# A change to a kernel

A Trainium2 kernel in raw Bass. Each change is traced through the code before it is run; then its result is given, and at the end why.

## The inputs

From the reference program:

~~~python
kernel_name = 'mk_xattn_ffn_d1_seqx_r8_46d9ff'
~~~

The reference program's inputs, by name, type and shape:

~~~text
x: float32 [64, 64, 128]
ctx_2048: float32 [64, 64, 256]
mask_BxS2_fk1: float32 [64, 64]
L0_xattn_W_src: float32 [256, 256]
L0_xattn_b_src: float32 [256]
L0_xattn_W_tgt: float32 [128, 128]
L0_xattn_b_tgt: float32 [128]
L0_xattn_W_out: float32 [128, 256]
L0_xattn_b_out: float32 [128]
L0_ffn_w_gate: float32 [352, 128]
L0_ffn_w_up: float32 [352, 128]
L0_ffn_w_down: float32 [128, 352]
~~~

## The kernel

This version passes the check below. Parts that the changes do not touch are left out, as marked.

~~~python
from contextlib import ExitStack
import concourse.bass as bass
from concourse import mybir
F32 = mybir.dt.float32
BF16 = mybir.dt.bfloat16
ALU = mybir.AluOpType
ACT = mybir.ActivationFunctionType
AX = mybir.AxisListType
P = 128
B, S, D = 64, 64, 128
C = 256
I = 352
H, HD = 8, 16
BLK = 16
TILES = 4
GT = TILES * P
NG = B * S // GT
NT = NG * TILES
PAIRS = H // 2
IP = 384
NB_X, NB_H = D // BLK, I // BLK
WP = 88
WR = I // WP
WBLK = 2 * WR * NB_X
WALL = WBLK + IP // BLK
UNITS = NT // 2
LAG = 6
EPS = 1e-5
BIG = 1e30
FLOOR = 1.0 + 2.0 ** -20
MAGIC = 2.0 ** 22
SIXTH_UP = (1.0 + 2.0 ** -22) / 6.0
TINY, TINY_UP = 1e-12, 1e-12 * (1.0 + 2.0 ** -22)
def on(g):
    return 0 <= g < NG
# ... lines 36 to 43 left out
def xattn_ffn(nc, x, ctxT, mask_pairs, mask_rows, WsT, bkvq, WtT, WoT, bo, wg, wu, wd, out):
    with ExitStack() as ctx:
        def sb(name, shape, dt=F32):
            return ctx.enter_context(nc.sbuf_tensor(name, shape, dt))
        def sem(name):
            return ctx.enter_context(nc.semaphore(name))
        ident = sb("ident", [P, P])
# ... lines 51 to 72 left out
        nm2, ve2, rs2 = (sb(n, [P, NT]) for n in ("nm2", "ve2", "rs2"))
        cT = [sb(f"cT{s}", [P, 2, GT]) for s in range(4)]
        xn = [sb(f"xn{s}", [P, TILES, D]) for s in range(2)]
        xnT = [sb(f"xnT{s}", [P, GT]) for s in range(3)]
        q_m = [sb(f"q_m{s}", [P, GT]) for s in range(2)]
        k_bd = [sb(f"k_bd{s}", [P, 2, GT]) for s in range(2)]
        val = [sb(f"val{s}", [P, TILES, 2, PAIRS, 2 * HD]) for s in range(2)]
        mx = [sb(f"mx{p}", [P, TILES, 2], BF16) for p in range(PAIRS)]
        prob = [[sb(f"prob{s}{p}", [P, TILES, 2 * S]) for p in range(PAIRS)] for s in range(2)]
        probT = [sb(f"probT{p}", [P, TILES, P]) for p in range(PAIRS)]
        den = sb("den", [P, TILES, PAIRS, 2])
        rden = sb("rden", [P, TILES, PAIRS, 2])
        rden_bc = sb("rden_bc", [P, TILES, D])
        updU = sb("updU", [P, GT])
        updT = sb("updT", [P, GT])
        xn2 = sb("xn2", [P, TILES * NB_X, BLK])
        am2, sc2, up2, iv2 = (sb(n, [P, TILES * NB_X]) for n in ("am2", "sc2", "up2", "iv2"))
        y2, a2, u2, r2 = (sb(n, [P, TILES * NB_X, BLK]) for n in ("y2", "a2", "u2", "r2"))
        xqT = [sb(f"xqT{s}", [P, GT]) for s in range(2)]
        hh = [sb(f"hh{i}", [P, 2 * NB_H, BLK]) for i in range(2)]
# ... lines 93 to 100 left out
        sg = [mask_bc[:, 2 * GT + i * I:2 * GT + (i + 1) * I] for i in range(2)]
        uh = mask_bc[:, 2 * GT + 2 * I:2 * GT + 4 * I].rearrange("p (t i) -> p t i", t=2)
        y_out = [mask_bc[:, s * GT:(s + 1) * GT].rearrange("p (t d) -> p t d", t=TILES) for s in range(2)]
        wq_am, wq_nsc, wq_up, wq_iv = (sb(n, [P, WALL]) for n in ("wq_am", "wq_nsc", "wq_up", "wq_iv"))
        warm = sb("warm", [P, TILES])
        a_pair = ctx.enter_context(nc.psum_tensor("a_pair", [P, 2, 512], F32))
        bank = {i: ctx.enter_context(nc.psum_tensor(f"bank{i}", [P, 512], F32)) for i in (0, 1, 4, 5, 6, 7)}
        banks = [a_pair[:, i - 2, :] if i in (2, 3) else bank[i] for i in range(8)]
        s_bank, av_bank, o_bank, w0, w1 = banks[0:4], banks[4], banks[5], banks[6], banks[7]
        gu_bank, ah, d_bank, t_bank = (w0, w1, av_bank), a_pair[:, :, 0:I], o_bank, banks[0:2]
        last_av = banks[1]
        ld_x = [sem(f"ld_x{g}") for g in range(NG)]
        ld_c = [sem(f"ld_c{g}") for g in range(NG)]
        ld_m = [sem(f"ld_m{g}") for g in range(NG)]
        ld_ws, ld_wt, ld_b, ld_o, ld_fw, ld_mb = (sem(n) for n in ("ld_ws", "ld_wt", "ld_b", "ld_o", "ld_fw", "ld_mb"))
        out_d = [sem(f"out_d{s}") for s in range(2)]
        c_zero, c_id, c_sel, c_head, c_bk, mb_zero, v_zero, hq_zero, w_zero, nm_ok, bo_pe, bo_ok = (
            sem(n) for n in ("c_zero", "c_id", "c_sel", "c_head", "c_bk", "mb_zero", "v_zero", "hq_zero",
                             "w_zero", "nm_ok", "bo_pe", "bo_ok"))
        w_t, w_sb, wam_ok, wup_ok, wiv_ok, wy_ok, wa_ok, wu_ok, wr_ok, wq_ok = (
            sem(n) for n in ("w_t", "w_sb", "wam_ok", "wup_ok", "wiv_ok", "wy_ok", "wa_ok", "wu_ok", "wr_ok", "wq_ok"))
        stat1, aggr1, var1, nm1_ok, rstd1, nb1_ok, xn_ok, xb_ok = (
            sem(n) for n in ("stat1", "aggr1", "var1", "nm1_ok", "rstd1", "nb1_ok", "xn_ok", "xb_ok"))
        pe_xnT, pe_k, pe_q, pe_v, pe_s, pe_mm, pe_T, pe_av, pe_rd, pe_o = (
            sem(n) for n in ("pe_xnT", "pe_k", "pe_q", "pe_v", "pe_s", "pe_mm", "pe_T", "pe_av", "pe_rd", "pe_o"))
        xnT_ok, k_ok, qm_ok, v_ok, mx_ok, p_ok, sum_ok, rd_ok, rb_ok, pT_ok, av_ok, updT_ok, x2_ok = (
            sem(n) for n in ("xnT_ok", "k_ok", "qm_ok", "v_ok", "mx_ok", "p_ok", "sum_ok", "rd_ok", "rb_ok", "pT_ok",
                             "av_ok", "updT_ok", "x2_ok"))
        stat2, aggr2, var2, nm2_ok, rstd2, xn2_ok, am2_ok, sc2_ok, up2_ok, iv2_ok, y2_ok, a2_ok, u2_ok, r2_ok, xq_ok = (
            sem(n) for n in ("stat2", "aggr2", "var2", "nm2_ok", "rstd2", "xn2_ok", "am2_ok", "sc2_ok", "up2_ok",
                             "iv2_ok", "y2_ok", "a2_ok", "u2_ok", "r2_ok", "xq_ok"))
        pe_x0, x0_ok, pe_t, t_ok, pe_g, pe_u, pe_dn = (
            sem(n) for n in ("pe_x0", "x0_ok", "pe_t", "t_ok", "pe_g", "pe_u", "pe_dn"))
        sg_ok, h_ok, amh_ok, uph_ok, ivh_ok, sch_ok, yh_ok, ah_ok, uh_ok, rh_ok, hq_ok, yo_ok = (
# ... lines 135 to 140 left out
        def tiles(g):
            return slice(g * TILES, (g + 1) * TILES)
        def past(eng, semaphore, value):
            if value > 0:
                eng.wait_ge(semaphore, value)
# ... lines 146 to 148 left out
            def load_x(g):
                sp.dma_start(x_all[:, tiles(g), :], x_tiles[:, tiles(g), :]).then_inc(ld_x[g], 16)
            def load_c(g):
                past(sp, pe_v, g - 3)
                sp.dma_start(cT[g % 4][:, :, :], cT_halves[:, :, g * GT:(g + 1) * GT]).then_inc(ld_c[g], 16)
            def load_m(g):
                t = slice(g * GT, (g + 1) * GT)
                sp.dma_start(mask_bc[:, t], mask_rows[:, t].to_broadcast([P, GT])).then_inc(ld_m[g], 16)
            def store(g):
                sp.wait_ge(yo_ok, g + 1)
                sp.dma_start(out_tiles[:, tiles(g), :], y_out[g % 2][:, :, :]).then_inc(out_d[g % 2], 16)
# ... lines 160 to 189 left out
        def _(pool):
            def rstd1_of(g):
                pool.wait_ge(aggr1, g + 1)
                nc.gpsimd.tensor_scalar(ve1[:, tiles(g)], mv1[:, tiles(g), 1], EPS, 1.0, ALU.add, ALU.mult).then_inc(var1, 1)
                nc.gpsimd.tensor_scalar(nm1[:, tiles(g)], mv1[:, tiles(g), 0], -1.0, 0.0, ALU.mult, ALU.add).then_inc(nm1_ok, 1)
                pool.wait_ge(var1, g + 1)
                nc.gpsimd.tensor_tensor(rs1[:, tiles(g)], ve1[:, tiles(g)], minus_half[:, :], ALU.pow).then_inc(rstd1, 1)
                pool.wait_ge(rstd1, g + 1)
                pool.wait_ge(nm1_ok, g + 1)
                nc.gpsimd.tensor_tensor(nb1[:, tiles(g)], nm1[:, tiles(g)], rs1[:, tiles(g)], ALU.mult).then_inc(nb1_ok, 1)
            def rstd2_of(g):
                pool.wait_ge(aggr2, g + 1)
                nc.gpsimd.tensor_scalar(ve2[:, tiles(g)], mv2[:, tiles(g), 1], EPS, 1.0, ALU.add, ALU.mult).then_inc(var2, 1)
                nc.gpsimd.tensor_scalar(nm2[:, tiles(g)], mv2[:, tiles(g), 0], -1.0, 0.0, ALU.mult, ALU.add).then_inc(nm2_ok, 1)
                pool.wait_ge(var2, g + 1)
                nc.gpsimd.tensor_tensor(rs2[:, tiles(g)], ve2[:, tiles(g)], minus_half[:, :], ALU.pow).then_inc(rstd2, 1)
            def xn2_of(g):
                pool.wait_ge(rstd2, g + 1)
                pool.wait_ge(nm2_ok, g + 1)
                pool.wait_ge(x2_ok, g + 1)
                past(pool, am2_ok, g)
                past(pool, y2_ok, g)
                for j in range(TILES):
                    n = g * TILES + j
                    last = nc.gpsimd.tensor_scalar(xn2[:, j * NB_X:(j + 1) * NB_X, :].rearrange("p n k -> p (n k)"),
                                                   x_all[:, n, :], nm2[:, n:n + 1], rs2[:, n:n + 1], ALU.add, ALU.mult)
                last.then_inc(xn2_ok, 1)
            def scales2_of(g):
                pool.wait_ge(am2_ok, g + 1)
                past(pool, iv2_ok, g)
                nc.gpsimd.tensor_scalar(up2[:, :], am2[:, :], SIXTH_UP, TINY_UP, ALU.mult, ALU.max).then_inc(up2_ok, 1)
                past(pool, xq_ok, g)
                nc.gpsimd.tensor_scalar(sc2[:, :], am2[:, :], -1.0 / 6.0, -TINY, ALU.mult, ALU.min).then_inc(sc2_ok, 1)
            def add_bias(g):
                pool.wait_ge(bo_ok, 1)
                pool.wait_ge(xn_ok, g + 1)
                xs = x_all[:, tiles(g), :]
                nc.gpsimd.tensor_tensor(xs, xs, b_out[:, :, :].to_broadcast([P, TILES, D]), ALU.add).then_inc(xb_ok, 1)
            def expand_reciprocals(g):
                pool.wait_ge(rd_ok, g + 1)
                past(pool, pe_rd, g)
                nc.gpsimd.tensor_copy(rden_bc[:, :, :].rearrange("r j (h d) -> r (j h) d", d=HD),
                                      rden[:, :, :, :].rearrange("r j p e -> r (j p e)").unsqueeze(2).to_broadcast(
                                          [P, TILES * H, HD])).then_inc(rb_ok, 1)
            def y_of(g):
                pool.wait_ge(iv2_ok, g + 1)
                past(pool, r2_ok, g)
                nc.gpsimd.tensor_tensor(y2[:, :, :], xn2[:, :, :],
                                        iv2[:, :].unsqueeze(2).to_broadcast([P, TILES * NB_X, BLK]),
                                        ALU.mult).then_inc(y2_ok, 1)
            def xq_of(g):
                pool.wait_ge(r2_ok, g + 1)
                pool.wait_ge(sc2_ok, g + 1)
                nc.gpsimd.tensor_tensor(xq_all[:, tiles(g), :].rearrange("p t (n k) -> p (t n) k", k=BLK),
                                        r2[:, :, :],
                                        sc2[:, :].unsqueeze(2).to_broadcast([P, TILES * NB_X, BLK]),
                                        ALU.mult).then_inc(xq_ok, 1)
            nc.gpsimd.memset(ident[:, :], 0.0).then_inc(c_zero, 1)
            nc.gpsimd.memset(neg_ident[:, :], 0.0).then_inc(c_zero, 1)
            nc.gpsimd.memset(sel[:, :, :], 0.0).then_inc(c_zero, 1)
            nc.gpsimd.memset(minus_half[:, :], -0.5).then_inc(c_zero, 1)
            pool.wait_ge(c_zero, 4)
            nc.gpsimd.affine_select(out=ident[:, :], in_=ident[:, :], compare_op=ALU.not_equal, fill=1.0,
                                    base=0, pattern=[[-1, P]], channel_multiplier=1).then_inc(c_id, 1)
            nc.gpsimd.affine_select(out=neg_ident[:, :], in_=neg_ident[:, :], compare_op=ALU.not_equal, fill=-1.0,
                                    base=0, pattern=[[-1, P]], channel_multiplier=1).then_inc(c_id, 1)
            nc.gpsimd.affine_select(out=sel[0:2, :, :], in_=sel[0:2, :, :], compare_op=ALU.not_equal, fill=1.0,
                                    base=0, pattern=[[-1, 2], [0, S]], channel_multiplier=1).then_inc(c_id, 1)
            for s in range(2):
                nc.gpsimd.memset(val[s][:, :, :, :, :], 0.0).then_inc(v_zero, 1)
            rstd1_of(0)
            pool.wait_ge(ld_mb, 16 * PAIRS)
            pool.wait_ge(mb_zero, 1)
            nc.gpsimd.tensor_scalar(neg_mask[:, tiles(0), :], mask_b[:, tiles(0), :], BIG, -BIG,
                                    ALU.mult, ALU.add).then_inc(nm_ok, 1)
            rstd1_of(1)
            nc.gpsimd.tensor_scalar(neg_mask[:, TILES:, :], mask_b[:, TILES:, :], BIG, -BIG,
                                    ALU.mult, ALU.add).then_inc(nm_ok, 1)
            for i in range(2):
                nc.gpsimd.memset(hq[i][:, :, I:IP], 0.0).then_inc(hq_zero, 1)
            rstd1_of(2)
            add_bias(0)
            def attn_step(k):
                g1, g3, g4, g5 = k, k - 2, k - 3, k - 4
                if on(g3):
                    expand_reciprocals(g3)
                if on(g4):
                    rstd2_of(g4)
                    xn2_of(g4)
                if on(g5):
                    xq_of(g5)
                if on(g4):
                    scales2_of(g4)
                if on(g1) and g1 > 0:
                    add_bias(g1)
                if k == 2:
                    pool.wait_ge(wiv_ok, 1)
                    nc.gpsimd.tensor_tensor(wq_y[:, :, :], w_all[:, :, :],
                                            wq_iv[:, :].unsqueeze(2).to_broadcast([P, WALL, BLK]),
                                            ALU.mult).then_inc(wy_ok, 1)
                if k == 4:
                    pool.wait_ge(wr_ok, 1)
                    nc.gpsimd.tensor_tensor(w_all[:, :, :], wq_u[:, :, :],
                                            wq_nsc[:, :].unsqueeze(2).to_broadcast([P, WALL, BLK]),
                                            ALU.mult).then_inc(wq_ok, 1)
                if on(g4):
                    y_of(g4)
                if on(g1 + 3):
                    rstd1_of(g1 + 3)
            for k in range(NG + 1):
                attn_step(k)
            expand_reciprocals(NG - 1)
            rstd2_of(NG - 2)
            xn2_of(NG - 2)
            def y_unit(u):
                i = u % 2
                pool.wait_ge(ivh_ok, u + 1)
                pool.wait_ge(h_ok, 2 * u + 2)
                past(pool, rh_ok, u - 1)
                nc.gpsimd.tensor_tensor(yh[i][:, :, :], hh[i][:, :, :],
                                        ivh[i][:, :].unsqueeze(2).to_broadcast([P, 2 * NB_H, BLK]),
                                        ALU.mult).then_inc(yh_ok, 1)
            def h_scales(u):
                pool.wait_ge(amh_ok, u + 1)
                past(pool, hq_ok, u - 3)
                nc.gpsimd.tensor_scalar(sch[u % 4][:, :], amh[u % 2][:, :], -1.0 / 6.0, -TINY,
                                        ALU.mult, ALU.min).then_inc(sch_ok, 1)
# ... lines 317 to 346 left out
        def _(act):
            def normalise1(g):
                act.wait_ge(nb1_ok, g + 1)
                act.wait_ge(ld_x[g], 16)
                past(act, pe_xnT, g - 1)
                for j in range(TILES):
                    n = g * TILES + j
                    last = nc.scalar.activation(xn[g % 2][:, j, :], x_all[:, n, :], ACT.Identity,
                                                bias=nb1[:, n:n + 1], scale=rs1[:, n:n + 1])
                last.then_inc(xn_ok, 1)
            def v_evac(g):
                s = g % 2
                act.wait_ge(pe_v, g + 1)
                past(act, pe_av, g - 1)
                act.wait_ge(v_zero, 2)
                vp = w0[:, :].rearrange("r (t p e d) -> r t p e d", t=TILES, p=PAIRS, e=2)
                for b in range(2):
                    for e in range(2):
                        last = nc.scalar.copy(val[s][64 * e:64 * e + 64, :, b, :, HD * e:HD * (e + 1)],
                                              vp[64 * b:64 * b + 64, :, :, e, :])
                last.then_inc(v_ok, 1)
            def av_evac(g):
                act.wait_ge(pe_av, g + 1)
                past(act, updT_ok, g)
                nc.scalar.copy(updU[:, :], (av_bank if g < NG - 1 else last_av)[:, :]).then_inc(av_ok, 1)
            def xnT_evac(g):
                act.wait_ge(pe_xnT, g + 1)
                past(act, pe_o, g - 2)
                nc.scalar.copy(xnT[g % 3][:, :], w0[:, :]).then_inc(xnT_ok, 1)
            def k_evac(g, e):
                act.wait_ge(pe_k, g + 1)
                past(act, pe_s, g - 1)
                act.wait_ge(c_bk, 1)
                evac = nc.scalar.activation(k_bd[g % 2][:, e, :], w1[:, :], ACT.Identity,
                                            bias=bk_of[:, e:e + 1], scale=head_of[:, e:e + 1])
                evac.then_inc(k_ok, 1)
            def exp(g, p):
                n = g * PAIRS + p
                act.wait_ge(pe_mm, n + 1)
                past(act, pe_T, n + 1 - 2 * PAIRS)
                past(act, sum_ok, n + 1 - 2 * PAIRS)
                nc.scalar.activation(prob[g % 2][p][:, :, :].rearrange("p j c -> p (j c)"), s_bank[p][:, :], ACT.Exp,
                                     scale=float(HD) ** -0.5).then_inc(p_ok, 1)
            def probT_evac(g, p):
                act.wait_ge(pe_T, g * PAIRS + p + 1)
                past(act, pe_av, g)
                nc.scalar.copy(probT[p][:, :, :].rearrange("p j c -> p (j c)"), s_bank[p][:, :]).then_inc(pT_ok, 1)
            def y2_abs(g):
                act.wait_ge(y2_ok, g + 1)
                past(act, r2_ok, g)
                nc.scalar.activation(a2[:, :, :], y2[:, :, :], ACT.Abs, scale=MAGIC).then_inc(a2_ok, 1)
            def weight_evac(c):
                act.wait_ge(w_t, c + 1)
                if c < 2:
                    nc.scalar.copy(guT[:, c, :], av_bank[:, 0:I]).then_inc(w_sb, 1)
                else:
                    nc.scalar.copy(wdT[:, :, :].rearrange("p c n -> p (c n)"), av_bank[:, 0:IP]).then_inc(w_sb, 1)
            def x0_evac():
                act.wait_ge(pe_x0, 1)
                nc.scalar.copy(xqT[0][:, :], w1[:, :]).then_inc(x0_ok, 1)
            def silu(n):
                act.wait_ge(pe_g, n + 1)
                past(act, h_ok, n - 1)
                nc.scalar.activation(sg[n % 2][:, :], gu_bank[2 * n % 3][:, 0:I], ACT.Silu).then_inc(sg_ok, 1)
# ... lines 411 to 416 left out
            def attn_step(k):
                g1, g2, g3, g4 = k, k - 1, k - 2, k - 3
                if 0 <= k - 6 < 3:
                    weight_evac(k - 6)
                if on(g2):
                    v_evac(g2)
                if k == 0:
                    xnT_evac(0)
                    k_evac(0, 0)
                    k_evac(0, 1)
                    normalise1(1)
                if on(g1) and k > 1:
                    normalise1(g1)
                if on(g3):
                    av_evac(g3)
                if on(g1) and k > 0:
                    xnT_evac(g1)
                    k_evac(g1, 0)
                if k == NG:
                    x0_evac()
                if on(g2):
                    exp(g2, 0)
                    exp(g2, 1)
                    exp(g2, 2)
                    probT_evac(g2, 0)
                    exp(g2, 3)
                    if k == NG:
                        nc.scalar.activation(warm[:, :], minus_half[:, :], ACT.Silu)
                    probT_evac(g2, 1)
                    probT_evac(g2, 2)
                if on(g1) and k > 0:
                    k_evac(g1, 1)
                if on(g2):
                    probT_evac(g2, 3)
                if k == 2:
                    act.wait_ge(wy_ok, 1)
                    nc.scalar.activation(wq_a[:, :, :], wq_y[:, :, :], ACT.Abs, scale=MAGIC).then_inc(wa_ok, 1)
                if on(g4) and g4 < NG - 3:
                    y2_abs(g4)
            for k in range(NG + 1):
                attn_step(k)
            def h_abs(u):
                act.wait_ge(yh_ok, u + 1)
                past(act, rh_ok, u)
                nc.scalar.activation(ah, yh[u % 2][:, :, :].rearrange("p (t n) k -> p t (n k)", t=2), ACT.Abs,
                                     scale=MAGIC).then_inc(ah_ok, 1)
            def xqT_evac(g):
                place = t_place["x", g]
                act.wait_ge(pe_t, place + 1)
                past(act, pe_u, (g - 1) * TILES)
                nc.scalar.copy(xqT[g % 2][:, :], t_bank[place % 2][:, :]).then_inc(t_ok, 1)
            def hT_evac(n):
                place = t_place["h", n]
                act.wait_ge(pe_t, place + 1)
                past(act, pe_dn, n - 1)
                nc.scalar.copy(hT[n % 2][:, :, :].rearrange("p c t -> p (c t)"),
                               t_bank[place % 2][:, 0:IP]).then_inc(t_ok, 1)
            for m in range(NT + LAG + 1):
                if m < NT:
                    silu(m)
                if m == 0:
                    av_evac(NG - 1)
                if m % TILES == 1 and on(m // TILES + 1):
                    xqT_evac(m // TILES + 1)
                if m == 0:
                    y2_abs(NG - 3)
                if m == 3:
                    y2_abs(NG - 2)
# ... lines 485 to 491 left out
        def _(dve):
# ... lines 493 to 505 left out
            def stats1(g):
                dve.wait_ge(ld_x[g], 16)
                stats(g, st1, mv1, stat1, aggr1)
            def stats2(g):
                dve.wait_ge(x2_ok, g + 1)
                stats(g, st2, mv2, stat2, aggr2)
            def q_masked(g):
# ... lines 513 to 517 left out
                nc.vector.scalar_tensor_tensor(out=q_m[g % 2][:, :], in0=w0[:, :], scalar=b_q,
                                               in1=mask_bc[:, g * GT:(g + 1) * GT],
                                               op0=ALU.add, op1=ALU.mult).then_inc(qm_ok, 1)
            def row_max(g, p):
                n = g * PAIRS + p
                dve.wait_ge(pe_s, g + 1)
                past(dve, pe_mm, n + 1 - PAIRS)
                nc.vector.tensor_reduce(mx[p][:, :, :].rearrange("r j e -> r (j e)"),
                                        s_bank[p][:, :].rearrange("r (h s) -> r h s", s=S),
                                        AX.X, ALU.max).then_inc(mx_ok, 1)
            def row_sum(g, p):
                dve.wait_ge(p_ok, g * PAIRS + p + 1)
                past(dve, rd_ok, g)
                nc.vector.tensor_reduce(den[:, :, p, :], prob[g % 2][p][:, :, :].rearrange("r j (e s) -> r j e s", e=2),
                                        AX.X, ALU.add).then_inc(sum_ok, 1)
            def reciprocals(g):
                dve.wait_ge(sum_ok, (g + 1) * PAIRS)
                past(dve, rb_ok, g)
                nc.vector.reciprocal(rden[:, :, :, :], den[:, :, :, :]).then_inc(rd_ok, 1)
            def update(g):
                dve.wait_ge(av_ok, g + 1)
                dve.wait_ge(pe_rd, g + 1)
                past(dve, pe_o, g)
                nc.vector.tensor_tensor(updT[:, :], o_bank[:, :], updU[:, :], ALU.mult).then_inc(updT_ok, 1)
            def x2_add(g):
                dve.wait_ge(pe_o, g + 1)
                dve.wait_ge(xb_ok, g + 1)
                xs = x_all[:, tiles(g), :]
                nc.vector.tensor_tensor(xs, o_bank[:, :].rearrange("p (t d) -> p t d", t=TILES), xs, ALU.add).then_inc(x2_ok, 1)
            def block_max(g):
                dve.wait_ge(xn2_ok, g + 1)
                past(dve, up2_ok, g)
                past(dve, sc2_ok, g)
                nc.vector.tensor_reduce(am2[:, :], xn2[:, :, :], AX.X, ALU.max,
                                        apply_absolute_value=True).then_inc(am2_ok, 1)
            def block_reciprocal(g):
                dve.wait_ge(up2_ok, g + 1)
                past(dve, y2_ok, g)
                nc.vector.reciprocal(iv2[:, :], up2[:, :]).then_inc(iv2_ok, 1)
# ... lines 557 to 575 left out
            def weights_round():
                dve.wait_ge(wa_ok, 1)
                nc.vector.scalar_tensor_tensor(out=wq_u[:, :, :], in0=wq_a[:, :, :], scalar=FLOOR * MAGIC,
                                               in1=wq_y[:, :, :], op0=ALU.max, op1=ALU.add).then_inc(wu_ok, 1)
                dve.wait_ge(wu_ok, 1)
                nc.vector.scalar_tensor_tensor(out=wq_u[:, :, :], in0=wq_a[:, :, :], scalar=FLOOR * MAGIC,
                                               in1=wq_u[:, :, :], op0=ALU.max, op1=ALU.subtract).then_inc(wr_ok, 1)
            dve.wait_ge(c_id, 3)
            for p in range(1, PAIRS):
                nc.vector.tensor_copy(sel[32 * p:32 * p + 2, :, :], sel[0:2, :, :]).then_inc(c_sel, 1)
            nc.vector.tensor_reduce(head_of[:, :], ident[:, :].rearrange("r (q e d) -> r e q d", e=2, d=HD),
                                    AX.XY, ALU.add).then_inc(c_head, 1)
            stats1(0)
            dve.wait_ge(c_head, 1)
            dve.wait_ge(ld_b, 16)
            nc.vector.tensor_scalar(bk_of[:, :], head_of[:, :], b_k, None, ALU.mult).then_inc(c_bk, 1)
            stats1(1)
            def attn_step(k):
                g1, g2, g3, g4 = k, k - 1, k - 2, k - 3
                if on(g4):
                    x2_add(g4)
                    stats2(g4)
                if on(g2):
                    for p in range(PAIRS):
                        row_max(g2, p)
                if on(g3):
                    update(g3)
                if on(g4):
                    block_max(g4)
                if on(g1):
                    q_masked(g1)
                if k == 0:
                    dve.wait_ge(bo_pe, 1)
                    dve.wait_ge(ld_o, 32)
                    nc.vector.tensor_tensor(b_out[:, 0, :], o_bank[:, 0:D], b_out[:, 0, :], ALU.add).then_inc(bo_ok, 1)
                    stats1(2)
                if on(g2):
                    for p in range(PAIRS):
                        row_sum(g2, p)
                        if p == 0 and on(g4):
                            block_reciprocal(g4)
                    reciprocals(g2)
                elif on(g4):
                    block_reciprocal(g4)
                if on(g1 + 3):
                    stats1(g1 + 3)
                if k == 1:
                    weights_scales()
                if k == 3:
                    weights_round()
                if k == NG:
                    x2_add(NG - 2)
                    stats2(NG - 2)
                if on(g4) and g4 < NG - 3:
                    s3_round(g4)
# ... lines 631 to 698 left out
        def _(pe):
# ... lines 700 to 704 left out
            def scores(g):
                s = g % 2
                pe.wait_ge(qm_ok, g + 1)
                pe.wait_ge(k_ok, 2 * g + 2)
                pe.wait_ge(nm_ok, 1 if g == 0 else 2)
                pe.wait_ge(c_sel, PAIRS - 1)
                past(pe, pT_ok, g * PAIRS)
                for p in range(PAIRS):
                    r = slice(32 * p, 32 * p + 2)
                    nc.tensor.matmul(s_bank[p][:, :], sel[r, :, :].rearrange("r b s -> r (b s)"),
                                     neg_mask[r, tiles(g), :].unsqueeze(2).to_broadcast([2, TILES, 2, S]),
                                     start=True, stop=False, skip_group_check=True)
                for j in range(TILES):
                    for b in range(2):
                        t = slice(j * P + b * S, j * P + (b + 1) * S)
                        for p in range(PAIRS):
                            r = slice(32 * p, 32 * p + 32)
                            last = nc.tensor.matmul(s_bank[p][64 * b:64 * b + 64, j * P:(j + 1) * P],
                                                    q_m[s][r, t], k_bd[s][r, :, t],
                                                    start=False, stop=True, skip_group_check=True)
                last.then_inc(pe_s, 1)
            def minus_max(g, p):
                pe.wait_ge(mx_ok, g * PAIRS + p + 1)
                nc.tensor.matmul(s_bank[p][:, :], neg_ident[:, :],
                                 mx[p][:, :, :].rearrange("r j e -> r (j e)").unsqueeze(2).to_broadcast([P, 2 * TILES, S]),
                                 start=False, stop=True, skip_group_check=True).then_inc(pe_mm, 1)
            def prob_transpose(g, p):
                pe.wait_ge(p_ok, g * PAIRS + p + 1)
                for j in range(TILES):
                    last = nc.tensor.transpose(s_bank[p][:, j * P:(j + 1) * P], prob[g % 2][p][:, j, :], ident[:, :])
                last.then_inc(pe_T, 1)
            def attend(g):
                pe.wait_ge(pT_ok, (g + 1) * PAIRS)
                pe.wait_ge(v_ok, g + 1)
                past(pe, av_ok, g)
                past(pe, w_sb, min(g - 3, 3))
                bank = av_bank if g < NG - 1 else last_av
                for j in range(TILES):
                    for b in range(2):
                        for p in range(PAIRS):
                            last = nc.tensor.matmul(bank[32 * p:32 * p + 32, j * P + b * S:j * P + (b + 1) * S],
                                                    val[g % 2][:, j, b, p, :], probT[p][:, j, b * S:(b + 1) * S],
                                                    start=True, stop=True)
                last.then_inc(pe_av, 1)
            def spread_reciprocals(g):
                pe.wait_ge(rb_ok, g + 1)
                past(pe, x2_ok, g)
                pe.wait_ge(bo_ok, 1)
                for j in range(TILES):
                    last = nc.tensor.transpose(o_bank[:, j * P:(j + 1) * P], rden_bc[:, j, :], ident[:, :])
                last.then_inc(pe_rd, 1)
            def xn_transpose(g):
                pe.wait_ge(xn_ok, g + 1)
                past(pe, v_ok, g)
                for j in range(TILES):
                    last = nc.tensor.transpose(w0[:, j * P:(j + 1) * P], xn[g % 2][:, j, :], ident[:, :])
                last.then_inc(pe_xnT, 1)
            def k_project(g):
                pe.wait_ge(ld_ws, 16)
                pe.wait_ge(ld_c[g], 16)
                past(pe, k_ok, 2 * g)
                for c in range(2):
                    last = nc.tensor.matmul(w1[:, :], wsT[:, c, 0:D], cT[g % 4][:, c, :], start=(c == 0), stop=(c == 1))
                last.then_inc(pe_k, 1)
            def q_project(g):
                pe.wait_ge(ld_wt, 16)
                pe.wait_ge(xnT_ok, g + 1)
                nc.tensor.matmul(w0[:, :], wtT[:, :], xnT[g % 3][:, :], start=True, stop=True).then_inc(pe_q, 1)
            def v_project(g, half):
# ... lines 774 to 778 left out
                if half:
                    last.then_inc(pe_v, 1)
            def out_project(g):
                pe.wait_ge(updT_ok, g + 1)
                for j in range(TILES):
                    t = slice(j * P, (j + 1) * P)
                    nc.tensor.matmul(o_bank[:, t], xnT[g % 3][:, t], woT[:, 0, :], start=True, stop=False)
                    last = nc.tensor.matmul(o_bank[:, t], updT[:, t], woT[:, 1, :], start=False, stop=True)
                last.then_inc(pe_o, 1)
            def weight_transpose(c):
                pe.wait_ge(wq_ok, 1)
                pe.wait_ge(av_ok, c + 4)
                if c < 2:
                    for r in range(WR):
                        b = (c * WR + r) * NB_X
                        last = nc.tensor.transpose(av_bank[:, r * WP:(r + 1) * WP], w_all[0:WP, b:b + NB_X, :].rearrange(
                            "p n k -> p (n k)"), ident[0:WP, 0:WP])
                else:
                    for r in range(IP // P):
                        b = WBLK + r * NB_X
                        last = nc.tensor.transpose(av_bank[:, r * P:(r + 1) * P], w_all[:, b:b + NB_X, :].rearrange(
                            "p n k -> p (n k)"), ident[:, :])
                last.then_inc(w_t, 1)
            def x0_transpose():
                pe.wait_ge(xq_ok, 1)
                pe.wait_ge(k_ok, 2 * NG)
                for j in range(TILES):
                    last = nc.tensor.transpose(w1[:, j * P:(j + 1) * P], xq_all[:, j, :], ident[:, :])
                last.then_inc(pe_x0, 1)
            def xq_transpose(g):
                place = t_place["x", g]
                pe.wait_ge(xq_ok, g + 1)
                pe.wait_ge(pT_ok, NT)
                past(pe, t_ok, place - 1)
                for j in range(TILES):
                    last = nc.tensor.transpose(t_bank[place % 2][:, j * P:(j + 1) * P], xq_all[:, g * TILES + j, :], ident[:, :])
                last.then_inc(pe_t, 1)
            def gate_up(n):
                g, j = n // TILES, n % TILES
                t = slice(j * P, (j + 1) * P)
                if n == 0:
                    pe.wait_ge(x0_ok, 1)
                    pe.wait_ge(w_sb, 2)
                    pe.wait_ge(v_ok, NG)
                if n == 1:
                    pe.wait_ge(av_ok, NG - 1)
                if g > 0:
                    pe.wait_ge(t_ok, t_place["x", g] + 1)
                past(pe, h_ok, n - 1)
                nc.tensor.matmul(gu_bank[2 * n % 3][:, 0:I], xqT[g % 2][:, t], guT[:, 0, :],
                                 start=True, stop=True).then_inc(pe_g, 1)
                past(pe, sg_ok, n)
                nc.tensor.matmul(gu_bank[(2 * n + 1) % 3][:, 0:I], xqT[g % 2][:, t], guT[:, 1, :],
                                 start=True, stop=True).then_inc(pe_u, 1)
            def h_transpose(n):
                place, u = t_place["h", n], n // 2
                pe.wait_ge(hq_ok, u + 1)
                pe.wait_ge(hq_zero, 2)
                past(pe, t_ok, place - 1)
                for c in range(3):
# ... lines 839 to 841 left out
            def down(n):
                g, j = n // TILES, n % TILES
                pe.wait_ge(t_ok, t_place["h", n] + 1)
                if j == 0:
                    past(pe, yo_ok, g)
                    pe.wait_ge(x2_ok, NG)
                    pe.wait_ge(w_sb, 3)
                for c in range(3):
                    last = nc.tensor.matmul(d_bank[:, j * P:(j + 1) * P], hT[n % 2][:, c, :], wdT[:, c, :],
                                            start=(c == 0), stop=(c == 2))
                last.then_inc(pe_dn, 1)
            pe.wait_ge(c_id, 3)
            def attn_step(k):
                g1, g2, g3 = k, k - 1, k - 2
                if on(g2):
                    scores(g2)
                if on(g3):
                    attend(g3)
                    spread_reciprocals(g3)
                if k == 0:
                    k_project(0)
                    xn_transpose(0)
                    q_project(0)
                    bias_of_values()
                elif on(g1):
                    xn_transpose(g1)
                    k_project(g1)
                if k == NG:
                    x0_transpose()
                if on(g2):
                    minus_max(g2, 0)
                    minus_max(g2, 1)
                if on(g1) and k > 0:
                    q_project(g1)
                if on(g2):
                    minus_max(g2, 2)
                    minus_max(g2, 3)
                    prob_transpose(g2, 0)
                if on(g1):
                    v_project(g1, 0)
                if on(g2):
                    prob_transpose(g2, 1)
                    prob_transpose(g2, 2)
                if on(g1):
                    v_project(g1, 1)
                if on(g2):
                    prob_transpose(g2, 3)
                if on(g3):
                    out_project(g3)
                if 0 <= k - 5 < 3:
                    weight_transpose(k - 5)
            for k in range(NG + 1):
                attn_step(k)
            gate_up(0)
            attend(NG - 1)
            for m in range(NT + LAG + 1):
                if 1 <= m < NT:
                    gate_up(m)
                if m == 1:
                    spread_reciprocals(NG - 1)
                if m == 2:
                    out_project(NG - 1)
                if m % TILES == 1 and on(m // TILES + 1):
                    xq_transpose(m // TILES + 1)
                if 0 <= m - LAG < NT:
                    h_transpose(m - LAG)
                if 0 <= m - LAG - 1:
                    down(m - LAG - 1)
def kernel(x, ctx_2048, mask_BxS2_fk1, L0_xattn_W_src, L0_xattn_b_src, L0_xattn_W_tgt, L0_xattn_b_tgt,
# ... lines 911 to 932 left out
    args = [nc.dram_tensor(f"in_{n}", a.shape, mybir.dt.from_np(a.dtype), kind="ExternalInput").ap()
            for n, a in arrays.items()]
    out = nc.dram_tensor("out_y", (B * S, D), F32, kind="ExternalOutput").ap()
# ... lines 936 to 939 left out
~~~

## The check

Each version is built for the chip and then run in the instruction-level simulator with its race detector on. The run must end, and the outputs must be finite and agree with the reference within bounds. A version can fail by a data race, a semaphore race, a deadlock, NaN or inf, wrong values, a read of memory that it has not written, or a refusal by the build. The simulator fills memory that was never written with NaN and refuses most reads of bytes that still belong to an earlier tile.

## Change 1, to the kernel above

~~~diff
--- before.py
+++ after.py
@@ -11,6 +11,7 @@
 C = 256
 I = 352
 H, HD = 8, 16
+VW = HD + 1
 BLK = 16
 TILES = 4
 GT = TILES * P
@@ -76,14 +77,12 @@
         xnT = [sb(f"xnT{s}", [P, GT]) for s in range(3)]
         q_m = [sb(f"q_m{s}", [P, GT]) for s in range(2)]
         k_bd = [sb(f"k_bd{s}", [P, 2, GT]) for s in range(2)]
-        val = [sb(f"val{s}", [P, TILES, 2, PAIRS, 2 * HD]) for s in range(2)]
+        val = [sb(f"val{s}", [P, TILES, 2, PAIRS, 2 * VW]) for s in range(2)]
         mx = [sb(f"mx{p}", [P, TILES, 2], BF16) for p in range(PAIRS)]
         prob = [[sb(f"prob{s}{p}", [P, TILES, 2 * S]) for p in range(PAIRS)] for s in range(2)]
         probT = [sb(f"probT{p}", [P, TILES, P]) for p in range(PAIRS)]
-        den = sb("den", [P, TILES, PAIRS, 2])
-        rden = sb("rden", [P, TILES, PAIRS, 2])
-        rden_bc = sb("rden_bc", [P, TILES, D])
-        updU = sb("updU", [P, GT])
+        rden = sb("rden", [P, TILES, H])
+        upd = sb("upd", [P, TILES, D])
         updT = sb("updT", [P, GT])
         xn2 = sb("xn2", [P, TILES * NB_X, BLK])
         am2, sc2, up2, iv2 = (sb(n, [P, TILES * NB_X]) for n in ("am2", "sc2", "up2", "iv2"))
@@ -104,28 +103,32 @@
         wq_am, wq_nsc, wq_up, wq_iv = (sb(n, [P, WALL]) for n in ("wq_am", "wq_nsc", "wq_up", "wq_iv"))
         warm = sb("warm", [P, TILES])
         a_pair = ctx.enter_context(nc.psum_tensor("a_pair", [P, 2, 512], F32))
-        bank = {i: ctx.enter_context(nc.psum_tensor(f"bank{i}", [P, 512], F32)) for i in (0, 1, 4, 5, 6, 7)}
-        banks = [a_pair[:, i - 2, :] if i in (2, 3) else bank[i] for i in range(8)]
+        s_pair, ao_pair = (ctx.enter_context(nc.psum_tensor(n, [P, 2, 512], F32)) for n in ("s_pair", "ao_pair"))
+        bank = {i: ctx.enter_context(nc.psum_tensor(f"bank{i}", [P, 512], F32)) for i in (6, 7)}
+        pairs = {0: s_pair, 2: a_pair, 4: ao_pair}
+        banks = [pairs[i - i % 2][:, i % 2, :] if i < 6 else bank[i] for i in range(8)]
         s_bank, av_bank, o_bank, w0, w1 = banks[0:4], banks[4], banks[5], banks[6], banks[7]
         gu_bank, ah, d_bank, t_bank = (w0, w1, av_bank), a_pair[:, :, 0:I], o_bank, banks[0:2]
-        last_av = banks[1]
+        attended = [(ao_pair if g < NG - 1 else s_pair)[:, :, :].rearrange("p c (t n) -> p (c t) n", t=2)[
+            :, :, 0:H * VW].rearrange("p t (h n) -> p t h n", n=VW) for g in range(NG)]
+        uT_bank = [av_bank if g < NG - 1 else o_bank for g in range(NG)]
         ld_x = [sem(f"ld_x{g}") for g in range(NG)]
         ld_c = [sem(f"ld_c{g}") for g in range(NG)]
         ld_m = [sem(f"ld_m{g}") for g in range(NG)]
         ld_ws, ld_wt, ld_b, ld_o, ld_fw, ld_mb = (sem(n) for n in ("ld_ws", "ld_wt", "ld_b", "ld_o", "ld_fw", "ld_mb"))
         out_d = [sem(f"out_d{s}") for s in range(2)]
-        c_zero, c_id, c_sel, c_head, c_bk, mb_zero, v_zero, hq_zero, w_zero, nm_ok, bo_pe, bo_ok = (
-            sem(n) for n in ("c_zero", "c_id", "c_sel", "c_head", "c_bk", "mb_zero", "v_zero", "hq_zero",
+        c_zero, c_id, c_sel, c_head, c_bk, mb_zero, v_zero, v_ones, hq_zero, w_zero, nm_ok, bo_pe, bo_ok = (
+            sem(n) for n in ("c_zero", "c_id", "c_sel", "c_head", "c_bk", "mb_zero", "v_zero", "v_ones", "hq_zero",
                              "w_zero", "nm_ok", "bo_pe", "bo_ok"))
         w_t, w_sb, wam_ok, wup_ok, wiv_ok, wy_ok, wa_ok, wu_ok, wr_ok, wq_ok = (
             sem(n) for n in ("w_t", "w_sb", "wam_ok", "wup_ok", "wiv_ok", "wy_ok", "wa_ok", "wu_ok", "wr_ok", "wq_ok"))
         stat1, aggr1, var1, nm1_ok, rstd1, nb1_ok, xn_ok, xb_ok = (
             sem(n) for n in ("stat1", "aggr1", "var1", "nm1_ok", "rstd1", "nb1_ok", "xn_ok", "xb_ok"))
-        pe_xnT, pe_k, pe_q, pe_v, pe_s, pe_mm, pe_T, pe_av, pe_rd, pe_o = (
-            sem(n) for n in ("pe_xnT", "pe_k", "pe_q", "pe_v", "pe_s", "pe_mm", "pe_T", "pe_av", "pe_rd", "pe_o"))
-        xnT_ok, k_ok, qm_ok, v_ok, mx_ok, p_ok, sum_ok, rd_ok, rb_ok, pT_ok, av_ok, updT_ok, x2_ok = (
-            sem(n) for n in ("xnT_ok", "k_ok", "qm_ok", "v_ok", "mx_ok", "p_ok", "sum_ok", "rd_ok", "rb_ok", "pT_ok",
-                             "av_ok", "updT_ok", "x2_ok"))
+        pe_xnT, pe_k, pe_q, pe_v, pe_s, pe_mm, pe_T, pe_av, pe_uT, pe_o = (
+            sem(n) for n in ("pe_xnT", "pe_k", "pe_q", "pe_v", "pe_s", "pe_mm", "pe_T", "pe_av", "pe_uT", "pe_o"))
+        xnT_ok, k_ok, qm_ok, v_ok, mx_ok, p_ok, rd_ok, pT_ok, upd_ok, updT_ok, x2_ok = (
+            sem(n) for n in ("xnT_ok", "k_ok", "qm_ok", "v_ok", "mx_ok", "p_ok", "rd_ok", "pT_ok", "upd_ok",
+                             "updT_ok", "x2_ok"))
         stat2, aggr2, var2, nm2_ok, rstd2, xn2_ok, am2_ok, sc2_ok, up2_ok, iv2_ok, y2_ok, a2_ok, u2_ok, r2_ok, xq_ok = (
             sem(n) for n in ("stat2", "aggr2", "var2", "nm2_ok", "rstd2", "xn2_ok", "am2_ok", "sc2_ok", "up2_ok",
                              "iv2_ok", "y2_ok", "a2_ok", "u2_ok", "r2_ok", "xq_ok"))
@@ -225,12 +228,6 @@
                 pool.wait_ge(xn_ok, g + 1)
                 xs = x_all[:, tiles(g), :]
                 nc.gpsimd.tensor_tensor(xs, xs, b_out[:, :, :].to_broadcast([P, TILES, D]), ALU.add).then_inc(xb_ok, 1)
-            def expand_reciprocals(g):
-                pool.wait_ge(rd_ok, g + 1)
-                past(pool, pe_rd, g)
-                nc.gpsimd.tensor_copy(rden_bc[:, :, :].rearrange("r j (h d) -> r (j h) d", d=HD),
-                                      rden[:, :, :, :].rearrange("r j p e -> r (j p e)").unsqueeze(2).to_broadcast(
-                                          [P, TILES * H, HD])).then_inc(rb_ok, 1)
             def y_of(g):
                 pool.wait_ge(iv2_ok, g + 1)
                 past(pool, r2_ok, g)
@@ -270,9 +267,7 @@
             rstd1_of(2)
             add_bias(0)
             def attn_step(k):
-                g1, g3, g4, g5 = k, k - 2, k - 3, k - 4
-                if on(g3):
-                    expand_reciprocals(g3)
+                g1, g4, g5 = k, k - 3, k - 4
                 if on(g4):
                     rstd2_of(g4)
                     xn2_of(g4)
@@ -298,7 +293,6 @@
                     rstd1_of(g1 + 3)
             for k in range(NG + 1):
                 attn_step(k)
-            expand_reciprocals(NG - 1)
             rstd2_of(NG - 2)
             xn2_of(NG - 2)
             def y_unit(u):
@@ -358,17 +352,17 @@
                 s = g % 2
                 act.wait_ge(pe_v, g + 1)
                 past(act, pe_av, g - 1)
-                act.wait_ge(v_zero, 2)
+                act.wait_ge(v_ones, 4)
                 vp = w0[:, :].rearrange("r (t p e d) -> r t p e d", t=TILES, p=PAIRS, e=2)
                 for b in range(2):
                     for e in range(2):
-                        last = nc.scalar.copy(val[s][64 * e:64 * e + 64, :, b, :, HD * e:HD * (e + 1)],
+                        last = nc.scalar.copy(val[s][64 * e:64 * e + 64, :, b, :, VW * e:VW * e + HD],
                                               vp[64 * b:64 * b + 64, :, :, e, :])
                 last.then_inc(v_ok, 1)
-            def av_evac(g):
-                act.wait_ge(pe_av, g + 1)
-                past(act, updT_ok, g)
-                nc.scalar.copy(updU[:, :], (av_bank if g < NG - 1 else last_av)[:, :]).then_inc(av_ok, 1)
+            def updT_evac(g):
+                act.wait_ge(pe_uT, g + 1)
+                past(act, pe_o, g)
+                nc.scalar.copy(updT[:, :], uT_bank[g][:, :]).then_inc(updT_ok, 1)
             def xnT_evac(g):
                 act.wait_ge(pe_xnT, g + 1)
                 past(act, pe_o, g - 2)
@@ -384,7 +378,6 @@
                 n = g * PAIRS + p
                 act.wait_ge(pe_mm, n + 1)
                 past(act, pe_T, n + 1 - 2 * PAIRS)
-                past(act, sum_ok, n + 1 - 2 * PAIRS)
                 nc.scalar.activation(prob[g % 2][p][:, :, :].rearrange("p j c -> p (j c)"), s_bank[p][:, :], ACT.Exp,
                                      scale=float(HD) ** -0.5).then_inc(p_ok, 1)
             def probT_evac(g, p):
@@ -427,13 +420,13 @@
                     normalise1(1)
                 if on(g1) and k > 1:
                     normalise1(g1)
-                if on(g3):
-                    av_evac(g3)
                 if on(g1) and k > 0:
                     xnT_evac(g1)
                     k_evac(g1, 0)
                 if k == NG:
                     x0_evac()
+                if on(g3):
+                    updT_evac(g3)
                 if on(g2):
                     exp(g2, 0)
                     exp(g2, 1)
@@ -474,8 +467,8 @@
             for m in range(NT + LAG + 1):
                 if m < NT:
                     silu(m)
-                if m == 0:
-                    av_evac(NG - 1)
+                if m == 1:
+                    updT_evac(NG - 1)
                 if m % TILES == 1 and on(m // TILES + 1):
                     xqT_evac(m // TILES + 1)
                 if m == 0:
@@ -525,20 +518,14 @@
                 nc.vector.tensor_reduce(mx[p][:, :, :].rearrange("r j e -> r (j e)"),
                                         s_bank[p][:, :].rearrange("r (h s) -> r h s", s=S),
                                         AX.X, ALU.max).then_inc(mx_ok, 1)
-            def row_sum(g, p):
-                dve.wait_ge(p_ok, g * PAIRS + p + 1)
-                past(dve, rd_ok, g)
-                nc.vector.tensor_reduce(den[:, :, p, :], prob[g % 2][p][:, :, :].rearrange("r j (e s) -> r j e s", e=2),
-                                        AX.X, ALU.add).then_inc(sum_ok, 1)
-            def reciprocals(g):
-                dve.wait_ge(sum_ok, (g + 1) * PAIRS)
-                past(dve, rb_ok, g)
-                nc.vector.reciprocal(rden[:, :, :, :], den[:, :, :, :]).then_inc(rd_ok, 1)
             def update(g):
-                dve.wait_ge(av_ok, g + 1)
-                dve.wait_ge(pe_rd, g + 1)
-                past(dve, pe_o, g)
-                nc.vector.tensor_tensor(updT[:, :], o_bank[:, :], updU[:, :], ALU.mult).then_inc(updT_ok, 1)
+                dve.wait_ge(pe_av, g + 1)
+                nc.vector.reciprocal(rden[:, :, :], attended[g][:, :, :, HD]).then_inc(rd_ok, 1)
+                dve.wait_ge(rd_ok, g + 1)
+                past(dve, pe_uT, g)
+                nc.vector.tensor_tensor(upd[:, :, :].rearrange("p t (h d) -> p t h d", d=HD), attended[g][:, :, :, 0:HD],
+                                        rden[:, :, :].unsqueeze(3).to_broadcast([P, TILES, H, HD]),
+                                        ALU.mult).then_inc(upd_ok, 1)
             def x2_add(g):
                 dve.wait_ge(pe_o, g + 1)
                 dve.wait_ge(xb_ok, g + 1)
@@ -590,16 +577,20 @@
             dve.wait_ge(ld_b, 16)
             nc.vector.tensor_scalar(bk_of[:, :], head_of[:, :], b_k, None, ALU.mult).then_inc(c_bk, 1)
             stats1(1)
+            dve.wait_ge(v_zero, 2)
+            for s in range(2):
+                for e in range(2):
+                    nc.vector.memset(val[s][64 * e:64 * e + 64, :, :, :, e * VW + HD], 1.0).then_inc(v_ones, 1)
             def attn_step(k):
                 g1, g2, g3, g4 = k, k - 1, k - 2, k - 3
                 if on(g4):
                     x2_add(g4)
                     stats2(g4)
+                if on(g3):
+                    update(g3)
                 if on(g2):
                     for p in range(PAIRS):
                         row_max(g2, p)
-                if on(g3):
-                    update(g3)
                 if on(g4):
                     block_max(g4)
                 if on(g1):
@@ -609,13 +600,7 @@
                     dve.wait_ge(ld_o, 32)
                     nc.vector.tensor_tensor(b_out[:, 0, :], o_bank[:, 0:D], b_out[:, 0, :], ALU.add).then_inc(bo_ok, 1)
                     stats1(2)
-                if on(g2):
-                    for p in range(PAIRS):
-                        row_sum(g2, p)
-                        if p == 0 and on(g4):
-                            block_reciprocal(g4)
-                    reciprocals(g2)
-                elif on(g4):
+                if on(g4):
                     block_reciprocal(g4)
                 if on(g1 + 3):
                     stats1(g1 + 3)
@@ -736,23 +721,22 @@
             def attend(g):
                 pe.wait_ge(pT_ok, (g + 1) * PAIRS)
                 pe.wait_ge(v_ok, g + 1)
-                past(pe, av_ok, g)
+                past(pe, updT_ok, g)
+                past(pe, x2_ok, g)
                 past(pe, w_sb, min(g - 3, 3))
-                bank = av_bank if g < NG - 1 else last_av
-                for j in range(TILES):
-                    for b in range(2):
-                        for p in range(PAIRS):
-                            last = nc.tensor.matmul(bank[32 * p:32 * p + 32, j * P + b * S:j * P + (b + 1) * S],
-                                                    val[g % 2][:, j, b, p, :], probT[p][:, j, b * S:(b + 1) * S],
-                                                    start=True, stop=True)
+                pe.wait_ge(bo_ok, 1)
+                for j in range(TILES):
+                    for p in range(PAIRS):
+                        for b in range(2):
+                            last = nc.tensor.matmul(
+                                attended[g][64 * b:64 * b + 64, j, 2 * p:2 * p + 2, :].rearrange("r h n -> r (h n)"),
+                                probT[p][:, j, b * S:(b + 1) * S], val[g % 2][:, j, b, p, :], start=True, stop=True)
                 last.then_inc(pe_av, 1)
-            def spread_reciprocals(g):
-                pe.wait_ge(rb_ok, g + 1)
-                past(pe, x2_ok, g)
-                pe.wait_ge(bo_ok, 1)
-                for j in range(TILES):
-                    last = nc.tensor.transpose(o_bank[:, j * P:(j + 1) * P], rden_bc[:, j, :], ident[:, :])
-                last.then_inc(pe_rd, 1)
+            def update_transpose(g):
+                pe.wait_ge(upd_ok, g + 1)
+                for j in range(TILES):
+                    last = nc.tensor.transpose(uT_bank[g][:, j * P:(j + 1) * P], upd[:, j, :], ident[:, :])
+                last.then_inc(pe_uT, 1)
             def xn_transpose(g):
                 pe.wait_ge(xn_ok, g + 1)
                 past(pe, v_ok, g)
@@ -787,7 +771,7 @@
                 last.then_inc(pe_o, 1)
             def weight_transpose(c):
                 pe.wait_ge(wq_ok, 1)
-                pe.wait_ge(av_ok, c + 4)
+                pe.wait_ge(updT_ok, c + 4)
                 if c < 2:
                     for r in range(WR):
                         b = (c * WR + r) * NB_X
@@ -808,7 +792,7 @@
             def xq_transpose(g):
                 place = t_place["x", g]
                 pe.wait_ge(xq_ok, g + 1)
-                pe.wait_ge(pT_ok, NT)
+                pe.wait_ge(upd_ok, NG)
                 past(pe, t_ok, place - 1)
                 for j in range(TILES):
                     last = nc.tensor.transpose(t_bank[place % 2][:, j * P:(j + 1) * P], xq_all[:, g * TILES + j, :], ident[:, :])
@@ -821,7 +805,7 @@
                     pe.wait_ge(w_sb, 2)
                     pe.wait_ge(v_ok, NG)
                 if n == 1:
-                    pe.wait_ge(av_ok, NG - 1)
+                    pe.wait_ge(updT_ok, NG - 1)
                 if g > 0:
                     pe.wait_ge(t_ok, t_place["x", g] + 1)
                 past(pe, h_ok, n - 1)
@@ -857,7 +841,6 @@
                     scores(g2)
                 if on(g3):
                     attend(g3)
-                    spread_reciprocals(g3)
                 if k == 0:
                     k_project(0)
                     xn_transpose(0)
@@ -868,6 +851,8 @@
                     k_project(g1)
                 if k == NG:
                     x0_transpose()
+                if on(g3):
+                    update_transpose(g3)
                 if on(g2):
                     minus_max(g2, 0)
                     minus_max(g2, 1)
@@ -898,7 +883,7 @@
                 if 1 <= m < NT:
                     gate_up(m)
                 if m == 1:
-                    spread_reciprocals(NG - 1)
+                    update_transpose(NG - 1)
                 if m == 2:
                     out_project(NG - 1)
                 if m % TILES == 1 and on(m // TILES + 1):
~~~

### Trace

1. The diff in order:
- `VW = HD + 1` is 17. `val` grows from 32 to 34 columns per pair. `den`, `rden_bc` and `updU` go, `rden` becomes [P, 4, 8], and `upd` [P, 4, 128] is new.
- PSUM becomes `s_pair` (banks 0,1), `a_pair` (2,3), `ao_pair` (4,5), `bank6` and `bank7`. `attended[g]` and `uT_bank[g]` replace `last_av`.
- Semaphores `v_ones`, `upd_ok`, `pe_uT` come; `sum_ok`, `rb_ok`, `av_ok`, `pe_rd` go.
- Pool loses `expand_reciprocals`.
- ACT: `v_evac` uses stride VW and waits `v_ones`; `updT_evac` replaces `av_evac` and runs later; `exp` loses its `sum_ok` wait.
- DVE: row sums go, `update` is rewritten and precedes `row_max`, and four memsets write the ones.
- PE: `attend` swaps operands, `update_transpose` replaces `spread_reciprocals`, and the waits in `weight_transpose`, `xq_transpose` and `gate_up(1)` are renamed.

2. Space. `val` goes from 1024 to 1088 floats, 512 B more over both slots. `updU` and `rden_bc` free 4096 B against 2048 B for `upd`. SBUF shrinks. PSUM is 3 x 2 + 2 = 8 banks, exactly the eight available. `pairs[i - i % 2][:, i % 2, :]` gives s_pair halves for 0,1, a_pair for 2,3, ao_pair for 4,5, each [P, 512].

3. View `attended`. Splitting 512 by t=2 gives n=256; (c t) has strides 512 and 256, so it merges into four steps of 256. Of each 256, columns 0:136 are used. Tile j=1 ends at float 256+136=392, inside its 512-float bank. A matmul writes heads 2p and 2p+1, 34 adjacent floats, within one bank.

4. Arithmetic. Partition 64e+s of `probT[p]` is key s of head e; columns b*S.. are the queries of b. `val` row 64e+s has data at 17e..17e+15, one at 17e+16, and zero elsewhere. Output row 64b+q, column 17e+d is that head's sum, and column 17e+16 its denominator. The feature index in `upd` is 16(2p+e)+d, equal to the old partition 32p+16e+d. The transpose puts it on that partition, with token j*P+64b+q as column. `woT` sees the same layout.

5. `start=True` on every small matmul clears bits over a bank and its quadrants. Does that lose anything? The Trainium skill's PSUM page says only bits are cleared, not data; each matmul is its own group with nothing added later, so all 32 land.

6. Initialisation of `val`. Pool memsets both slots whole, `v_zero` 2. DVE waits 2, then writes columns 16 and 33 on their own halves, four increments. ACT waits `v_ones` 4 and writes 0:16 and 17:33. PE waits `v_ok`. No unwritten or unordered byte. Startup cycle? Pool's memsets precede `rstd1_of(0)` and need only `c_zero` and work before it; DVE's `c_id` wait is met earlier. None.

7. New DVE operands. The reciprocal reads one PSUM tensor, [P,4,8] strided, and writes SBUF. The multiply has one PSUM input (steps 256, 17, 1) and one SBUF input (8, 1, 0): three free dimensions each, fitting the three 3-D patterns of the tensor-tensor layout. Both start at partition 0. The memsets write SBUF at partitions 0 and 64. Matmul operands are SBUF, output starts 0 or 64, with K=128, M=64, N=34.

8. Same-engine hazards in `update`. The skill's VectorE page says the DRAIN does not protect a read after write; `dve.wait_ge(rd_ok, g + 1)` does. Can reciprocal g overwrite `rden` under multiply g-1? `x2_add(g-1)` runs before it and waits `pe_o` g, which follows `updT_ok`, `pe_uT` and `upd_ok` g. For g=7, `x2_add(6)` at k=8 serves. `upd` reuse is covered by `past(dve, pe_uT, g)`.

9. Banks 4 and 5, middle trip k=5 (g3=3). `attend(3)` waits `updT_ok` 3 (bank 4 evacuated, hence `attended[2]` read) and `x2_ok` 3 (bank 5 read). DVE reads both after `pe_av` 4. PE meanwhile writes `w0` and `w1`. `update_transpose(3)` writes bank 4 after `upd_ok` 4. `out_project(3)` writes bank 5 only after `updT_ok` 4. For g=0, `bo_ok` 1 orders the DVE read of `o_bank`.

10. Weights. `weight_transpose(0)` at k=5 writes bank 4 after `updT_ok` 4, the evacuation of g=3. `attend(4)` waits `w_sb` 1, `attend(5)` 2, `attend(6)` 3. `weight_evac(2)` is first in ACT step 8, so `attend(6)` in PE step 8 can proceed.

11. Cycles in step k. PE: scores, attend, xn_transpose, k_project, update_transpose, minus_max. ACT: v_evac, normalise, xnT_evac, k_evac(.,0), updT_evac, exp. DVE: x2_add, stats2, update, row_max. `attend(k-2)` needs `updT_ok` k-2, made in ACT step k-1, and `x2_add(k-3)`, which comes before `update` on DVE and needs `out_project(k-3)` from PE step k-1. `update` needs only `attend`; `update_transpose` needs only `update`; minus_max needs the later `row_max`. At k=2 counts of zero skip `past`. At k=8 `x0_transpose` needs `xq_ok` 1 and `k_ok` 16, both earlier. No cycle.

12. `updT` reuse: `past(act, pe_o, g)` holds the copy until `out_project(g-1)` has read it. `exp` without `sum_ok`: the printed remaining readers of `prob` are the transposes, held by `pe_T`.

13. The last group. `attend(7)` writes banks 0,1 after `pT_ok` 32, so all probT copies are done. `x2_ok` 7 comes from `x2_add(6)` at the end of DVE step 8, needing `out_project(6)`, already issued. `update_transpose(7)` writes bank 5, free by that `x2_ok`; `out_project(7)` rewrites it after `updT_ok` 8. `gate_up(1)` takes bank 4 after `updT_ok` 7. `xq_transpose(1)` takes a t_bank after `upd_ok` 8, so the DVE read of `s_pair` is over.

14. Tail cycle? At m=1 PE runs `gate_up(1)`, needing `sg_ok` 1, then waits for `update(7)`. ACT runs silu(1), then waits `pe_uT` 8. `update(7)` is called in lines left out. DVE work ahead of it that needs only groups 0 and 1 of gate/up is served by both queues; work needing `pe_g` 3 would not be. The printed lines do not show its position, and no failure follows from them.

15. Forecast: no race, cycle or wrong value follows from the printed lines. The riskiest new access is `attended[g]` across banks 4 and 5, shared with weights, biases and projections; `past(pe, updT_ok, g)` with `past(pe, x2_ok, g)` and the `w_sb` and `bo_ok` waits closes it. The residual risk is the hidden DVE tail. A pass is expected.

Verdict before the run: it passes the check (chance of passing: 82 in 100).

### Result

The version passed the check. It also gave the right result on a Trainium2 chip.

## Why change 1 passed

A near version failed with a data race:

~~~text
RaceCondition: Serialization hazard (Pool instruction with Q7 core 0 writing SBUF partitions 64-79 then Pool instruction with Q7 core 4 writing SBUF partitions 64-79): the earlier instruction is Pool instruction #18 and engine Pool is only synchronized with Pool instructions through #14 when the current instruction issues; two Q7 cores both reading, or both writing, the same 16 SBUF partitions at the same time can corrupt data and hang the Pool engine (seen on trn2 hardware). Make the Pool engine wait for the earlier instruction's completion before it issues the current one.
Earlier instruction:
[cut]
~~~

From that version to this one:

~~~diff
--- before.py
+++ after.py
@@ -255,8 +255,4 @@
             for s in range(2):
                 nc.gpsimd.memset(val[s][:, :, :, :, :], 0.0).then_inc(v_zero, 1)
-            pool.wait_ge(v_zero, 2)
-            for s in range(2):
-                for e in range(2):
-                    nc.gpsimd.memset(val[s][64 * e:64 * e + 64, :, :, :, e * VW + HD], 1.0).then_inc(v_ones, 1)
             rstd1_of(0)
             pool.wait_ge(ld_mb, 16 * PAIRS)
@@ -582,4 +578,8 @@
             nc.vector.tensor_scalar(bk_of[:, :], head_of[:, :], b_k, None, ALU.mult).then_inc(c_bk, 1)
             stats1(1)
+            dve.wait_ge(v_zero, 2)
+            for s in range(2):
+                for e in range(2):
+                    nc.vector.memset(val[s][64 * e:64 * e + 64, :, :, :, e * VW + HD], 1.0).then_inc(v_ones, 1)
             def attn_step(k):
                 g1, g2, g3, g4 = k, k - 1, k - 2, k - 3
~~~

The fragile place is the ones column in `val`. The passing code writes it with `nc.vector.memset(val[s][64 * e:64 * e + 64, :, :, :, e * VW + HD], 1.0)` after `dve.wait_ge(v_zero, 2)`. `v_evac` then waits for `v_ones` 4, so the zeros, ones and values are ordered.

The near version issued those four memsets on Pool. By the rule in the message, Q7 cores are counted from the operand's start partition. With `e = 1`, core 0 therefore writes partitions 64-79; in an operand that starts at 0 and spans all 128, core 4 writes them. The earlier instruction is likely the last ones memset (`s = 1`, `e = 1`). The later one is likely the `ve1` `tensor_scalar` in `rstd1_of(0)`, since the cut message does not print the pair. Its `pool.wait_ge(aggr1, g + 1)` waits on DVE work, not on the Pool memset. The bytes differ, yet two cores write the same 16 partitions.

The GPSIMD page adds that consecutive Pool instructions are no barrier between cores. On DVE no Q7 core takes part. Pool's remaining `val` memsets start at partition 0, as does the next instruction, so the core map stays the same. Banks 4 and 5, shared by `attended`, are held by `past(pe, updT_ok, g)` and `past(pe, x2_ok, g)` with the `w_sb` and `bo_ok` waits.

The trace in hindsight. The forecast was right. Step 6 decided the place that the near version broke: it follows zeros, ones and values through `v_zero` 2 and `v_ones` 4. It treats this as byte ordering only and does not mention Q7 cores, so the Pool hazard avoided by using DVE goes unnamed. Steps 9, 10 and 13 recount correctly: `attend(3)` waits for 3 and 3, `attend(6)` for `w_sb` 3, and `attend(7)` for `pT_ok` 32 and `x2_ok` 7. Step 14 rested on left-out lines, namely where `update(7)` is called in the DVE tail; the result settles that this tail does not deadlock. Step 12 relied on the printed readers of `prob`, and the run reported no race there.

To carry over. When a change adds Pool instructions on a partition slice that does not start at 0, count the Q7 cores from each operand's start and check for a Pool completion wait before the next Pool instruction that reaches the same 16 partitions through another core. A wait on another engine's semaphore supplies that order only if it implies the Pool instruction has completed.
